# A change to a kernel

A Trainium2 kernel in raw Bass. Each change is traced through the code before it is run; then its result is given, and at the end why.

## The inputs

From the reference program:

~~~python
kernel_name = 'mk_adaln_ffn_d2_seqx_r4_f4bc80'
~~~

The reference program's inputs, by name, type and shape:

~~~text
x: float32 [32, 256, 256]
cond_8: float32 [32, 8]
L0_cond_W_up: float32 [8, 512, 256]
L0_cond_b_up: float32 [8, 512]
L0_cond_W_gate: float32 [8, 512, 256]
L0_cond_b_gate: float32 [8, 512]
L0_cond_W_down: float32 [8, 256, 512]
L0_cond_b_down: float32 [8, 256]
L0_ffn_attn_norm_w: float32 [256]
L0_ffn_ffn_norm_w: float32 [256]
L0_ffn_wq: float32 [256, 256]
L0_ffn_wk: float32 [64, 256]
L0_ffn_wv: float32 [64, 256]
L0_ffn_wo: float32 [256, 256]
L0_ffn_gate_w: float32 [8, 256]
L0_ffn_expert_w: float32 [8, 256, 256]
L1_cond_W_base: float32 [256, 256]
L1_cond_b_base: float32 [256]
L1_cond_As: float32 [8, 16, 256]
L1_cond_Bs: float32 [8, 256, 16]
L1_ffn_gate_w: float32 [16, 256]
L1_ffn_Wg: float32 [16, 512, 256]
L1_ffn_Wu: float32 [16, 512, 256]
L1_ffn_Wd: float32 [16, 256, 512]
L1_ffn_Ws_g: float32 [512, 256]
L1_ffn_Ws_u: float32 [512, 256]
L1_ffn_Ws_d: float32 [256, 512]
~~~

## The kernel

This version passes the check below. Parts that the changes do not touch are left out, as marked.

~~~python
from contextlib import ExitStack
import concourse.bass as bass
from concourse import mybir
F32 = mybir.dt.float32
F32R = mybir.dt.float32r
BF16 = mybir.dt.bfloat16
SP, PE = mybir.EngineType.SP, mybir.EngineType.PE
U32 = mybir.dt.uint32
ALU = mybir.AluOpType
ACT = mybir.ActivationFunctionType
AX_X = mybir.AxisListType.X
P = 128
B, S, D = 32, 256, 256
# ... lines 14 to 20 left out
        engine.wait_ge(semaphore, value)
def after(j, par):
    return (j, 1) if par == 0 else (j + 1, 0)
def before(j, par):
    return (j, 0) if par == 1 else (j - 1, 1)
def rolled(engine, first, body, last, written_out=1):
    first()
    body(0, 0, False, True)
    body(0, 1, True, True)
    with engine.Fori(1, PAIRS - written_out) as j:
        body(j, 0, True, True)
        body(j, 1, True, True)
    for j in range(PAIRS - written_out, PAIRS):
        body(j, 0, True, True)
        body(j, 1, True, j < PAIRS - 1)
    last()
def alone(engine):
    engine.nop(nofuse=True)
def exact_product(nc, out, lhs, rhs, start, stop):
    (lhs_hi, lhs_lo), (rhs_hi, rhs_lo) = lhs, rhs
    nc.tensor.matmul(out, lhs_hi, rhs_lo, start=start, stop=False)
    nc.tensor.matmul(out, lhs_lo, rhs_hi, start=False, stop=False)
    return nc.tensor.matmul(out, lhs_hi, rhs_hi, start=False, stop=stop)
NH, NKV, HD = 16, 4, 16
G = NH // NKV
VW = NKV * HD
# ... lines 47 to 60 stand in the diff
        self.norm = sb("at_norm", [P, KT])
        self.norm_q = sb("at_norm_q", [P, KT])
        self.wqk_raw = sb("wqk_raw", [P, KT, QB + 1, P])
        self.wqk_hi = sb("wqk_hi", [P, KT, QB + 1, P], F32R)
        self.wqk_lo = sb("wqk_lo", [P, KT, QB + 1, P], F32R)
        self.wv_raw = sb("wv_raw", [P, KT, VW])
        self.wv = sb("wv", [P, KT, 2 * VW], F32R)
        self.wo_raw = sb("wo_raw", [P, KT, D])
        self.wo_hi = sb("wo_hi", [P, KT, D], F32R)
        self.wo_lo = sb("wo_lo", [P, KT, D], F32R)
        self.norm2 = sb("norm2", [P, KT])
        self.gate_raw = sb("gate_raw", [P, KT, EM])
        self.gate = sb("gate", [P, KT, 2 * EM], F32R)
        self.earlier_raw = sb("earlier_raw", [P, P])
        self.earlier = sb("earlier", [P, P], BF16)
        self.ones = sb("ones", [P, P], BF16)
        self.iota = sb("expert_iota", [P, EM])
        self.region = sb("region", [P, EM])
        self.rules = sb("rules", [P, RULES])
        self.tile_index = sb("tile_index", [1, 3 * TILES0])
        self.own_row = sb("own_row", [P, EM])
# ... lines 82 to 88 stand in the diff
        def sb(name, shape, dt=F32):
            return ctx.enter_context(nc.sbuf_tensor(name, shape, dt))
        cond_sb = sb("cond_sb", [B, E0])
        cond_top = sb("cond_top", [B, 8])
        cond_arg = sb("cond_arg", [B, 8], U32)
        expert_col = sb("expert_col", [B, B])
        expert_t = sb("expert_t", [B, B])
        expert_row = sb("expert_row", [1, B], U32)
        ug_raw = [sb(f"ug_raw{p}", [P, UG + 2 * HT0]) for p in range(2)]
        dn_raw = [sb(f"dn_raw{p}", [P, DN + D]) for p in range(2)]
        x_raw = [sb(f"x_raw{p}", [P, KT, S]) for p in range(2)]
        ug_bias = [sb(f"ug_bias{p}", [P, 2 * HT0]) for p in range(2)]
        dn_bias = [sb(f"dn_bias{p}", [P, D]) for p in range(2)]
        ug_hi = [sb(f"ug_hi{p}", [P, UG], F32R) for p in range(2)]
        ug_lo = [sb(f"ug_lo{p}", [P, UG], F32R) for p in range(2)]
        dn_hi = [sb(f"dn_hi{p}", [P, DN], F32R) for p in range(2)]
        dn_lo = [sb(f"dn_lo{p}", [P, DN], F32R) for p in range(2)]
        x_hi = [sb(f"x_hi{p}", [P, KT, S], F32R) for p in range(2)]
        x_lo = [sb(f"x_lo{p}", [P, KT, S], F32R) for p in range(2)]
        act_up = [sb(f"act_up{q}", [P, 2, S]) for q in range(2)]
        hid = [sb(f"hid{q}", [P, 2, S]) for q in range(2)]
        hid_hi = [sb(f"hid_hi{p}", [P, HT0, S], F32R) for p in range(2)]
        hid_lo = [sb(f"hid_lo{p}", [P, HT0, S], F32R) for p in range(2)]
        c0_sb = [sb(f"c0_sb{p}", [P, TT, D]) for p in range(2)]
        ps_up = [ctx.enter_context(nc.psum_tensor(f"ps_up{q}", [P, 2, S], F32)) for q in range(2)]
        ps_gate = [ctx.enter_context(nc.psum_tensor(f"ps_gate{q}", [P, 2, S], F32)) for q in range(2)]
# ... lines 115 to 127 left out
        silu_done = sem("silu_done")
        hid_done = sem("hid_done")
        hid_hi_done = sem("hid_hi_done")
        hid_lo_done = sem("hid_lo_done")
        down_done = sem("down_done")
        c0_done = sem("c0_done")
        c0_out, c0_last = front.c0_out, front.c0_last
        WRITTEN_OUT = 6
        WEIGHTS = 20
        ug_part_hi = sem("ug_part_hi")
        ug_part_lo = sem("ug_part_lo")
        PARTS = 4
        def part_of_ug(tile, n):
            q, g = divmod(n, 2)
            return tile.rearrange("p (g k h) -> p g k h", g=2, k=KT)[:, g, :, 2 * q * P:2 * (q + 1) * P]
        def is_at(j, par, i):
            return isinstance(j, int) and 2 * j + par == i
        block = ctx.enter_context(nc.Block())
        @block.sync
        def _(sp):
            sp.dma_start(cond_sb[:], cond).then_inc(cond_in, 16)
            def load_x(j, par):
                i = 2 * j + par
                until(sp, x_hi_done, i - 1)
                alone(sp)
                until(sp, x_lo_done, i - 1)
                sp.dma_start(x_raw[par][:], x_t[bass.ds(i, 1)].rearrange("b p k s -> (b p) k s")).then_inc(x_in[par], 16)
# ... lines 155 to 161 stand in the diff
                return sp.value_load(expert_row[0:1, bass.ds(i, 1)], min_val=0, max_val=E0 - 1)
            def load_up_gate(j, par):
                i = 2 * j + par
                e = picked(i)
                until(sp, ug_hi_done, 2 * i - 2)
                alone(sp)
                until(sp, ug_lo_done, i - 1)
                sp.dma_start(ug_raw[par][:], w_ug[bass.ds(e, 1)].rearrange("e p n -> (e p) n")).then_inc(ug_in[par], 16)
            def load_down(j, par):
                i = 2 * j + par
                e = picked(i)
                until(sp, dn_hi_done, 2 * i - 2)
                alone(sp)
                until(sp, dn_lo_done, i - 1)
                sp.dma_start(dn_raw[par][:], w_dn[bass.ds(e, 1)].rearrange("e p n -> (e p) n")).then_inc(dn_in[par], 16)
            load_up_gate(0, 0)
            load_x(0, 1)
            load_up_gate(0, 1)
            load_down(0, 0)
            load_constants()
            load_up_gate(1, 0)
            load_x(1, 0)
            load_down(0, 1)
            load_up_gate(1, 1)
            load_x(1, 1)
            load_down(1, 0)
# ... lines 188 to 203 left out
            front.move_odd_heads(sp, 0, front.q_t[0])
            sp.wait_ge(c0_done, B)
            sp.dma_start(c0[B - 1:B].rearrange("b p t d -> (b p) t d"), c0_sb[1][:]).then_inc(c0_last, 16)
        @block.scalar
        def _(act):
            def x_high(j, par):
# ... lines 210 to 212 left out
                nc.scalar.activation(x_hi[par][:], x_raw[par][:], ACT.Copy).then_inc(x_hi_done, 1)
            def ug_high(j, par):
# ... lines 215 to 217 left out
                nc.scalar.activation(ug_hi[par][:], ug_raw[par][:, 0:UG], ACT.Copy).then_inc(ug_hi_done, 1)
                until(act, silu_done, 4 * i - 4)
                until(act, hid_done, 4 * i - 4)
                nc.scalar.activation(ug_bias[par][:], ug_raw[par][:, UG:UG + 2 * HT0], ACT.Copy).then_inc(ug_hi_done, 1)
            def silu(j, par, q):
                i = 2 * j + par
                act.wait_ge(ug_hi_done, 2 * i + 2)
                act.wait_ge(up_gate_done, 2 * i + q + 1)
                until(act, hid_done, 4 * i + 2 * q - 2)
                for m in range(2):
                    t = 2 * q + m
                    nc.scalar.activation(act_up[q][:, m, :], ps_up[q][:, m, :], ACT.Silu,
                                         bias=ug_bias[par][:, t:t + 1]).then_inc(silu_done, 1)
            def hid_high(j, par, q):
                i = 2 * j + par
                act.wait_ge(hid_done, 4 * i + 2 * q + 2)
                until(act, down_done, i - 1)
                nc.scalar.activation(hid_hi[par][:, 2 * q:2 * q + 2, :], hid[q][:], ACT.Copy).then_inc(hid_hi_done, 1)
            def dn_high(j, par):
                i = 2 * j + par
                act.wait_ge(dn_in[par], 16 * j + 16)
                until(act, down_done, i - 1)
                until(act, c0_done, i - 1)
                nc.scalar.activation(dn_hi[par][:], dn_raw[par][:, 0:DN], ACT.Copy).then_inc(dn_hi_done, 1)
                nc.scalar.activation(dn_bias[par][:], dn_raw[par][:, DN:DN + D], ACT.Copy).then_inc(dn_hi_done, 1)
            def first_ug_high():
                act.wait_ge(ug_in[0], 16)
                for n in range(PARTS):
                    nc.scalar.activation(part_of_ug(ug_hi[0][:], n), part_of_ug(ug_raw[0][:, 0:UG], n), ACT.Copy).then_inc(ug_hi_done if n == PARTS - 1 else ug_part_hi, 1)
                nc.scalar.activation(ug_bias[0][:], ug_raw[0][:, UG:UG + 2 * HT0], ACT.Copy).then_inc(ug_hi_done, 1)
            def weights_high(n):
# ... lines 249 to 255 stand in the diff
                elif n in (2, 4):
                    t = n // 2 - 1
                    act.wait_ge(at.w_hi_done, 1)
                    nc.scalar.activation(at.wqk_hi[:, t, 0:QB], at.wqk_raw[:, t, 0:QB], ACT.Copy, scale=at.norm_q[:, t:t + 1]).then_inc(at.w_hi_done, 1)
                    nc.scalar.activation(at.wqk_hi[:, t, QB], at.wqk_raw[:, t, QB], ACT.Copy, scale=at.norm[:, t:t + 1]).then_inc(at.w_hi_done, 1)
                elif n in (3, 5):
                    t = n // 2 - 1
                    nc.scalar.activation(at.wv[:, t, 0:VW], at.wv_raw[:, t], ACT.Copy, scale=at.norm[:, t:t + 1]).then_inc(at.w_hi_done, 1)
                    nc.scalar.activation(at.gate[:, t, 0:EM], at.gate_raw[:, t], ACT.Copy, scale=at.norm2[:, t:t + 1]).then_inc(at.w_hi_done, 1)
                elif n == 6:
                    nc.scalar.activation(at.wo_hi[:], at.wo_raw[:], ACT.Copy).then_inc(at.w_hi_done, 1)
            def first():
                x_high(0, 0)
                first_ug_high()
                x_high(0, 1)
            def body(j, par, has_prev, has_next):
                if has_next:
                    ug_high(*after(j, par))
                silu(j, par, 0)
                dn_high(j, par)
                silu(j, par, 1)
                hid_high(j, par, 0)
                if has_next and not (isinstance(j, int) and j == PAIRS - 1):
                    x_high(j + 1, par)
                if is_at(j, par, 30):
                    front.normalise(act, 1)
# ... lines 282 to 291 left out
                elif is_at(j, par, 30):
                    front.keep_q(act, 0, front.q_t[0])
            rolled(act, first, body, lambda: None, WRITTEN_OUT)
        @block.gpsimd
        def _(pool):
            def store(j, par):
                i = 2 * j + par
                pool.wait_ge(c0_done, i + 1)
                pool.dma_start(c0[bass.ds(i, 1)].rearrange("b p t d -> (b p) t d"), c0_sb[par][:]).then_inc(c0_out[par], 16)
# ... lines 301 to 309 left out
        def _(dve):
# ... lines 311 to 367 left out
            def weights_low(n):
                if n == 1:
                    nc.vector.memset(at.ones[:], 1.0).then_inc(at.w_lo_done, 1)
                elif n in (2, 3, 4, 5):
                    t = n // 2 - 1
                    dve.wait_ge(at.w_hi_done, 2 * n + 2)
                    if n % 2 == 0:
                        parts = ((at.wqk_lo[:, t, 0:QB], at.wqk_raw[:, t, 0:QB], at.norm_q, at.wqk_hi[:, t, 0:QB]),
                                 (at.wqk_lo[:, t, QB], at.wqk_raw[:, t, QB], at.norm, at.wqk_hi[:, t, QB]))
                    else:
                        parts = ((at.wv[:, t, VW:2 * VW], at.wv_raw[:, t], at.norm, at.wv[:, t, 0:VW]),
                                 (at.gate[:, t, EM:2 * EM], at.gate_raw[:, t], at.norm2, at.gate[:, t, 0:EM]))
                    for lo, raw, norm, hi in parts:
                        nc.vector.scalar_tensor_tensor(out=lo, in0=raw, scalar=norm[:, t:t + 1], in1=hi.bitcast(F32),
                                                       op0=ALU.mult, op1=ALU.subtract).then_inc(at.w_lo_done, 1)
                elif n == 6:
                    dve.wait_ge(at.w_hi_done, at.HIGHS)
                    nc.vector.tensor_tensor(at.wo_lo[:], at.wo_raw[:], at.wo_hi[:].bitcast(F32), ALU.subtract).then_inc(at.w_lo_done, 1)
# ... lines 386 to 415 left out
        def _(pe):
            def up_gate(j, par):
# ... lines 418 to 425 left out
                for q in range(2):
                    until(pe, hid_done, 4 * i - 2 + 2 * q)
                    until(pe, silu_done, 4 * i - 2 + 2 * q)
                    for g, ps in ((0, ps_up[q]), (1, ps_gate[q])):
# ... lines 430 to 433 left out
                        for m in range(2):
                            cols = slice((2 * q + m) * P, (2 * q + m + 1) * P)
# ... lines 436 to 439 left out
            def down(j, par):
# ... lines 441 to 447 left out
                for t in range(TT):
                    for h in range(HT0):
                        toks = slice(t * P, (t + 1) * P)
# ... lines 451 to 453 left out
            def body(j, par, has_prev, has_next):
                up_gate(j, par)
                if is_at(j, par, 29):
                    pe.wait_ge(at.const_in, 16 * at.LOADS)
                    pe.wait_ge(at.w_hi_done, at.HIGHS)
                    pe.wait_ge(at.w_lo_done, at.LOWS)
                    front.turn_norm(pe, 0, at.ident)
# ... lines 461 to 474 left out
MASKED = -1e30
# ... lines 476 to 487 left out
class Front:
    BATCHES = 2
    def __init__(self, nc, ctx, bank_ctx, sem, at, c0):
        def sb(name, shape, dt=F32):
            return ctx.enter_context(nc.sbuf_tensor(name, shape, dt))
        self.nc, self.at, self.c0 = nc, at, c0
# ... lines 494 to 502 left out
        self.q_t = [sb(f"q_t{n}", [P, G, S]) for n in range(self.BATCHES)]
        self.k_t = [sb(f"k_t{n}", [P, S]) for n in range(self.BATCHES)]
        self.v = [sb(f"v{n}", [P, TT, NKV, 32]) for n in range(self.BATCHES)]
# ... lines 506 to 529 left out
    def load(self, sp, b):
        until(sp, self.normed_done, 2 * b - 2)
        sp.dma_start(self.c0n[b % 2][:], self.c0[b:b + 1].rearrange("b p t d -> (b p) t d")).then_inc(self.c0n_in[b % 2], 16)
# ... lines 533 to 546 left out
    def normalise(self, act, b):
        act.wait_ge(self.rstd_done, b + 1)
        for t in range(TT):
            self.nc.scalar.activation(self.normed[:, t, :], self.c0n[b % 2][:, t, :], ACT.Copy, scale=self.rstd[:, t:t + 1]).then_inc(self.normed_done, 1)
    def turn_norm(self, pe, b, ident):
        until(pe, self.b_free, 2 * b)
        pe.wait_ge(self.normed_done, 2 * b + 2)
        for t in range(TT):
            for k in range(KT):
                last = self.nc.tensor.transpose(self.piece_b[:, k * S + t * P:k * S + (t + 1) * P], self.normed[:, t, k * P:(k + 1) * P], ident[:])
        last.then_inc(self.norm_t_done, 1)
    def norm_high(self, act, b):
        act.wait_ge(self.norm_t_done, b + 1)
        self.nc.scalar.activation(self.nt_hi[:].rearrange("p k s -> p (k s)"), self.piece_b[:], ACT.Copy).then_inc(self.nt_hi_done, 1)
# ... lines 561 to 564 left out
    def keys_values(self, pe):
        at, nt_hi, nt_lo = self.at, self.nt_hi, self.nt_lo
# ... lines 567 to 569 left out
        for t in range(TT):
            toks = slice(t * P, (t + 1) * P)
# ... lines 572 to 575 left out
    def keep_kv(self, dve, b, k_t, v):
# ... lines 577 to 579 left out
        self.nc.vector.tensor_scalar(k_t[:], self.piece_b[:, 0:S], self.at.one_rows[:], None, ALU.add)
        both = self.piece_b[:, S:512].rearrange("p (t a g d) -> p t g d a", t=TT, a=2, g=NKV)
# ... lines 582 to 585 left out
        at = self.at
# ... lines 587 to 591 left out
    def keep_q(self, act, b, q_t):
        act.wait_ge(self.queries_done, b + 1)
        self.nc.scalar.activation(q_t[:, 0:G:2, :], self.piece_a[:].rearrange("p (j s) -> p j s", j=2), ACT.Copy).then_inc(self.a_free, 1)
    def move_odd_heads(self, sp, b, q_t):
        for g in range(NKV):
            sp.dma_start(q_t[32 * g:32 * g + HD, 1:G:2, :], q_t[32 * g + HD:32 * g + HALF, 0:G:2, :]).then_inc(self.odd_heads_in[b % 2], 16)
def beside(nc, out, width, rows, toks, weights, start):
    hi, lo = rows
    nc.tensor.matmul(out, hi[:, 0, toks], weights[:, 0, :], start=start, stop=False)
    nc.tensor.matmul(out[:, 0:width], lo[:, 0, toks], weights[:, 0, 0:width], start=False, stop=False)
def beside_last(nc, out, width, rows, toks, weights):
    hi, lo = rows
    nc.tensor.matmul(out[:, 0:width], lo[:, 1, toks], weights[:, 1, 0:width], start=False, stop=False)
    return nc.tensor.matmul(out, hi[:, 1, toks], weights[:, 1, :], start=False, stop=True)
def attention_phase(nc, sem, c0, at, front, x, sums, sorted_rows, results, routes, shared, we_source, later_weights, shared_sources, ended):
    with ExitStack() as ctx:
        def sb(name, shape, dt=F32):
            return ctx.enter_context(nc.sbuf_tensor(name, shape, dt))
# ... lines 610 to 620 left out
        q_t = front.q_t + [sb(f"q_t{n}", [P, G, S]) for n in range(Front.BATCHES, 4)]
        k_t = front.k_t + [sb(f"k_t{n}", [P, S]) for n in range(Front.BATCHES, 4)]
        v = front.v + [sb(f"v{n}", [P, TT, NKV, 32]) for n in range(Front.BATCHES, 4)]
        neg_max = [sb(f"neg_max{q}", [P, NKV, G]) for q in range(2)]
        shift = [sb(f"shift{q}", [NH, P]) for q in range(2)]
        weights_diag1 = [sb(f"weights_diag1_{p}", [P, NKV, G * P]) for p in range(2)]
        weights_diag0 = sb("weights_diag0", [P, NKV, G * P])
        weights_full = sb("weights_full", [P, NKV, G * P])
        ot_sb = [sb(f"ot_sb{q}", [P, G, P]) for q in range(2)]
        rinv = [sb(f"rinv{q}", [P, G, NKV]) for q in range(2)]
# ... lines 631 to 637 left out
        top = sb("top", [P, 2 * TT, 8])
# ... lines 639 to 676 left out
        rows_sb = [q_t[n // 2][:, 2 * (n % 2):2 * (n % 2) + 2, :] for n in range(8)]
# ... lines 678 to 699 left out
        scores_done = sem("scores_done")
        max_done = sem("max_done")
        shift_in = [sem(f"shift_in{q}") for q in range(2)]
        turned_done = [sem(f"at_turned_done{g}") for g in range(NKV)]
# ... lines 704 to 733 left out
        WE_PARTS = 8
# ... lines 735 to 754 left out
        def slot(round_, g):
            return ring[(4 * round_ + g) % SLOTS]
# ... lines 757 to 776 left out
        def _(sp):
            def load_to_add(b):
# ... lines 779 to 781 left out
                sp.dma_start(c0r[b[1] % 2][:], c0[bass.ds(times(1, b, 0), 1)].rearrange("b p t d -> (b p) t d")).then_inc(c0r_in[b[1] % 2], 16)
# ... lines 783 to 786 left out
            def move_shift(b, q):
                sp.wait_ge(b_free, per_b(f"shift_q{q}", later(b, -q)) + 1)
                sp.dma_start(q_t[b[1] % 4][HD:P:32, :, q * P:(q + 1) * P], shift[q][:]).then_inc(shift_in[q], 16)
            def move_odd_heads(i):
                sp.wait_ge(a_free, per_a("q", i) + 1)
                front.move_odd_heads(sp, i[1] + 2, q_t[(i[1] + 2) % 4])
# ... lines 793 to 801 left out
            def load_later(n):
                if n < WE_PARTS:
                    sp.dma_start(part_of(routes.we, n), part_of(we_source, n)).then_inc(routes.we_in, 16)
                else:
                    dst, src, arrived = later_weights[n - WE_PARTS]
                    sp.dma_start(dst[:], src).then_inc(arrived, 16)
            def load_rows(s):
                if s == 0:
                    sp.wait_ge(turned_done[NKV - 1], 3 * (B - 1))
# ... lines 811 to 813 left out
                if s == 6:
                    sp.wait_ge(turned_done[NKV - 1], 3 * B)
# ... lines 816 to 851 left out
            for s in range(STEPS):
# ... lines 853 to 855 left out
                elif s == 4:
                    sp.wait_ge(values_done[1], NKV * (B - 1))
                    sp.dma_start(shared.raw_places[0], shared_sources[0]).then_inc(shared.raw_in, 16)
                elif s == 10:
                    sp.wait_ge(values_done[1], NKV * B)
                    for place, source in zip(shared.raw_places[1:], shared_sources[1:]):
                        sp.dma_start(place, source).then_inc(shared.raw_in, 16)
# ... lines 863 to 874 left out
        def _(pool):
# ... lines 876 to 879 left out
            def keep_earlier(b, q):
                tile = weights_diag1[b[1] % 2] if q else weights_diag0
                for g in range(NKV):
# ... lines 883 to 961 left out
        def _(act):
# ... lines 963 to 969 left out
            def exps(b, r, groups):
                tile = (weights_diag1[b[1] % 2], weights_diag0, weights_full)[r]
                for g in groups:
                    act.wait_ge(turned_done[g], times(3, b, r + 1))
                    nc.scalar.activation(tile[:, g, :], slot(2 * r, g)[:], ACT.Exp).then_inc(exp_done, 1)
# ... lines 975 to 977 left out
            def empty_values(i, q):
                act.wait_ge(values_done[q], times(NKV, later(i, -q), NKV))
                nc.scalar.activation(ot_sb[q][:].rearrange("p j s -> p (j s)"), piece_a[:], ACT.Copy).then_inc(a_free, 1)
            def h_high(i):
                act.wait_ge(h_t_done, times(1, i, -1))
                nc.scalar.activation(ht_hi[:].rearrange("p k s -> p (k s)"), piece_b[:], ACT.Copy).then_inc(ht_hi_done, 1)
            def out_high(i):
                act.wait_ge(out_t_done, times(1, i, 0))
                nc.scalar.activation(o_hi[:].rearrange("p k s -> p (k s)"), piece_b[:], ACT.Copy).then_inc(o_hi_done, 1)
            def keep_shift(i):
                act.wait_ge(max_t_done, times(2, i, 3))
                nc.scalar.activation(shift[1][:], piece_b[0:NH, 0:P], ACT.Copy).then_inc(b_free, 1)
            def body(i):
# ... lines 991 to 1018 left out
                if has_next:
                    front.keep_q(act, i[1] + 2, q_t[(i[1] + 2) % 4])
# ... lines 1021 to 1026 left out
                for part in weight_parts(i):
                    act.wait_ge(routes.we_in, 16 * WE_PARTS)
                    nc.scalar.activation(part_of(routes.we_hi, part), part_of(routes.we, part), ACT.Copy,
                                         scale=at.norm2[:, part // 4:part // 4 + 1]).then_inc(we_hi_done, 1)
            over_batches(body)
            def high(s):
                act.wait_ge(so_turned_done, s + 1)
                until(act, product_done, s - 2)
                nc.scalar.activation(t_hi[s % 3], turned[s % 3], ACT.Copy).then_inc(so_hi_done, 1)
            def keep(s):
                act.wait_ge(product_done, s + 1)
                until(act, stored[s % 4], 16 * (s // 4))
                nc.scalar.activation(done_sb[s % 4], product[s % 3], ACT.Copy).then_inc(so_kept_done, 1)
# ... lines 1040 to 1063 left out
        def _(dve):
            def maxima(b, r, g):
                dve.wait_ge(scores_done, times(12, b, 4 * r + g + 1))
                bank_ = slot(2 * r + 1, g)[:]
                if r < 2:
                    out, src = neg_max[1][:, g, 2 * r:2 * r + 2], bank_.rearrange("p (j s) -> p j s", j=2)
                else:
                    out, src = neg_max[0][:, g, :], bank_.rearrange("p (j s) -> p j s", j=G)
                nc.vector.tensor_reduce(out, src, AX_X, ALU.max, negate=True).then_inc(max_done, 1)
# ... lines 1073 to 1075 left out
            def by_head():
                return piece_a[:].rearrange("p (j g c) -> p j g c", j=G, g=NKV)
# ... lines 1078 to 1080 left out
            def divide(i, q):
                dve.wait_ge(rinv_done, times(2, later(i, -1), 2 if q else 1))
                out = o[:, q, :].rearrange("p (g j d) -> p j g d", g=NKV, j=G)
                nc.vector.tensor_tensor(out, by_head()[:, :, :, 0:HD], rinv[q][:].unsqueeze(3).broadcast_to([P, G, NKV, HD]), ALU.mult).then_inc(a_free, 1)
# ... lines 1085 to 1190 left out
            def place_a(n):
                passed, passed_jump = over_tiles(q_t[0], EARLY), over_tiles(q_t[1], EARLY)
# ... lines 1193 to 1476 left out
                    gains(s - 31)
                elif 33 <= s < 33 + 2 * EM:
                    move_rows(s - 33)
                shared.low(dve, s - 50)
        @block.tensor
        def _(pe):
            def ring_free(b_max, b_exp):
                until(pe, max_done, no_more_than(b_max, 12 * B))
                until(pe, exp_done, no_more_than(b_exp, 12 * B))
            def scores(i, r):
                b = later(i, 1)
                if r == 0:
                    ring_free(times(12, i, 12), times(12, i, 2))
                    until(pe, b_free, per_b("kv", later(i, -1)) + 1)
                    pe.wait_ge(odd_heads_in[(i[1] + 1) % 2], 16 * NKV * ((i[1] + 1) // 2 + 1))
                elif r == 1:
                    ring_free(times(12, i, 16), times(12, i, 4))
                else:
                    ring_free(times(12, i, 20), times(12, i, 8))
                n, q = b[1] % 4, 0 if r == 2 else 1
                keys = (q + 1) * P
                heads_ = range(2 * r, 2 * r + 2) if q else range(G)
                for c, j in enumerate(heads_):
                    for g in range(NKV):
                        rows = slice(32 * g, 32 * g + HD)
                        if r and c == 0 and g >= 2:
# ... lines 1503 to 1511 stand in the diff
                    pe.wait_ge(shift_in[1], times(16, i, 16))
                elif r == 1:
                    ring_free(times(12, i, 14), times(12, i, 4))
                    pe.wait_ge(shift_in[0], times(16, i, 16))
                else:
                    ring_free(times(12, i, 18), times(12, i, 8))
                n = i[1] % 4
                q, k = ((1, 1), (0, 0), (1, 0))[r]
                for g in range(NKV):
                    rows = slice(32 * g, 32 * g + HD + 1)
                    nc.tensor.matmul(slot(2 * r, g)[:], k_t[n][rows, k * P:(k + 1) * P], q_t[n][rows, :, q * P:(q + 1) * P],
                                     start=True, stop=True).then_inc(turned_done[g], 1)
            def take_a(name, i):
                until(pe, a_free, per_a(name, i))
            def take_b(name, i):
                until(pe, b_free, per_b(name, i))
            def values(i, q):
                b = later(i, -1) if q else i
                take_a(f"values_q{q}", i)
                if q:
                    pe.wait_ge(exp_done, times(12, b, 12))
                    pe.wait_ge(kept_done, times(8, b, 4))
                    parts = ((weights_diag1[b[1] % 2], 1), (weights_full, 0))
                else:
                    pe.wait_ge(kept_done, times(8, b, 8))
                    parts = ((weights_diag0, 0),)
                for c, (tile, k) in enumerate(parts):
                    for g in range(NKV):
# ... lines 1540 to 1543 left out
            def turn_max(i, q):
# ... lines 1545 to 1547 left out
                nc.tensor.transpose(piece_b[0:NH, 0:P], neg_max[q][:].rearrange("p g j -> p (g j)"), at.ident[:]).then_inc(max_t_done, 1)
            def heads(i, q):
                take_a(f"heads_q{q}", i)
                for j in range(G):
                    last = nc.tensor.transpose(piece_a[:, j * P:(j + 1) * P], ot_sb[q][:, j, :], at.ident[:])
                last.then_inc(heads_done, 1)
            def turn_rows(src):
                for t in range(TT):
                    for k in range(KT):
                        last = nc.tensor.transpose(piece_b[:, k * S + t * P:k * S + (t + 1) * P], src[:, t, k * P:(k + 1) * P], at.ident[:])
# ... lines 1558 to 1578 left out
            def project_out(i):
                take_a("out_proj", i)
                pe.wait_ge(b_free, per_b("out_t", later(i, -1)) + 1)
                for t in range(TT):
                    toks = slice(t * P, (t + 1) * P)
# ... lines 1584 to 1599 left out
            def gate(i, first):
# ... lines 1601 to 1603 left out
                for t in range(TT):
                    toks = slice(t * P, (t + 1) * P)
# ... lines 1606 to 1652 left out
            pe.wait_ge(at.const_in, 16 * at.LOADS)
            pe.wait_ge(at.w_hi_done, at.HIGHS)
            pe.wait_ge(at.w_lo_done, at.LOWS)
            over_batches(body)
            def turn_tile(s):
# ... lines 1658 to 1664 left out
                for c in range(2):
                    for k in range(KT):
                        last = nc.tensor.transpose(turned[s % 3][:, c, k, :], rows_sb[s % 8][:, c, k * P:(k + 1) * P], at.ident[:])
# ... lines 1668 to 1719 left out
        def sb(name, shape, dt=F32):
            return ctx.enter_context(nc.sbuf_tensor(name, shape, dt))
# ... lines 1722 to 1731 left out
class SharedWeights:
    PARTS = 8
    def __init__(self, nc, ctx, sem):
        def sb(name, shape, dt=F32):
            return ctx.enter_context(nc.sbuf_tensor(name, shape, dt))
# ... lines 1737 to 1743 left out
        self.cond = sb("lo_cond", [ER, B])
# ... lines 1745 to 1759 left out
    def high(self, act, n):
        if 0 <= n < self.PARTS:
            if n == 0:
                act.wait_ge(self.raw_in, 16 * 4)
            self.nc.scalar.activation(self.parts[n][0], self.raw[n], ACT.Copy).then_inc(self.hi_done, 1)
# ... lines 1765 to 1779 left out
class Selection:
    SETS = ((0, 2), (2, 3), (3, 4))
    ROUNDS = CAP // 8
    def __init__(self, nc, ctx, sem, logits, slot_row, slot_weight):
        def sb(name, shape, dt=F32):
            return ctx.enter_context(nc.sbuf_tensor(name, shape, dt))
# ... lines 1786 to 1789 left out
        self.top = sb("tk_top", [P, TT, 2 * GB])
# ... lines 1791 to 1797 left out
        self.at = sb("at", [P, GROUPS, CAP], U32)
        self.rows = sb("rows", [P, GROUPS, CAP])
# ... lines 1800 to 1810 left out
        first, last = self.SETS[s]
# ... lines 1812 to 1830 left out
    def turn(self, pe, s, bank, ident):
        pe.wait_ge(self.soft_step[s], 5)
        for g in range(self.count(s)):
            for t in range(TT):
                last = self.nc.tensor.transpose(bank[:, g, t * P:(t + 1) * P], self.scores[:, t, g * P:(g + 1) * P], ident[:])
        last.then_inc(self.turned_done[s], 1)
    def keep(self, act, s, bank):
        act.wait_ge(self.turned_done[s], 1)
        first, last = self.SETS[s]
        self.nc.scalar.activation(self.work[:, first:last, :], bank[:, 0:last - first, :], ACT.Copy).then_inc(self.work_set[s], 1)
    def own(self, s):
        return enumerate(range(*self.SETS[s]))
    def best(self, dve, s, r):
        eight = slice(8 * r, 8 * r + 8)
# ... lines 1845 to 1851 left out
    def find(self, dve, s, r):
        eight = slice(8 * r, 8 * r + 8)
# ... lines 1854 to 1856 left out
    def replace(self, dve, s, r):
        eight = slice(8 * r, 8 * r + 8)
# ... lines 1859 to 1866 left out
    def slots(self, dve, s):
        first, last = self.SETS[s]
        n = last - first
        own = slice(first, last)
# ... lines 1871 to 1873 left out
        self.nc.vector.tensor_tensor(self.rows[:, own], self.at[:, own], self.row0[:, own].unsqueeze(2).broadcast_to([P, n, CAP]), ALU.add).then_inc(self.rows_done[s], 1)
        dve.wait_ge(self.rows_done[s], 1)
        for g in range(first, last):
            self.nc.vector.transpose(self.rows_t[:, g, :], self.rows[:, g, :]).then_inc(self.rows_done[s], 1)
# ... lines 1878 to 1881 left out
class FirstExpert:
# ... lines 1883 to 1899 left out
    def high(self, act, n):
        if n == 0:
            act.wait_ge(self.gu_in, 16)
        self.nc.scalar.activation(self.part(self.gu_hi, n), self.part(self.gu_raw, n), ACT.Copy).then_inc(self.gu_hi_part if n < 3 else self.gu_hi_done, 1)
# ... lines 1904 to 1922 left out
def lora_shared_phase(nc, sem, sums, results, routes, shared, x1, ident, hs, logits, out, out_out, ended, slot_row, slot_weight, first_row, first_expert, first_weights):
    with ExitStack() as ctx:
        def sb(name, shape, dt=F32):
            return ctx.enter_context(nc.sbuf_tensor(name, shape, dt))
        def bank(name, shape):
            return ctx.enter_context(nc.psum_tensor(name, shape, F32))
        cond_sb, wb_sb, bb_sb, b_raw = shared.cond, shared.wb, shared.bb, shared.b_raw
# ... lines 1930 to 2001 left out
        def _(sp):
# ... lines 2003 to 2019 left out
            def body(j, par, has_prev, has_next):
# ... lines 2021 to 2024 left out
                if is_at(j, par, 20):
                    sp.dma_start(chosen.row0[:], first_row).then_inc(chosen.row0_in, 16)
                    for dst, source, arrived in first_weights:
                        sp.dma_start(dst, source).then_inc(arrived, 16)
# ... lines 2029 to 2077 left out
        def _(act):
            def b_high(j, par):
# ... lines 2080 to 2082 left out
                nc.scalar.activation(b_hi[:], b_scaled[:], ACT.Copy).then_inc(b_hi_done, 1)
            def weff_high(j, par):
# ... lines 2085 to 2087 left out
                nc.scalar.activation(weff_hi[:], weff[:], ACT.Copy).then_inc(weff_hi_done, 1)
            def x1_high(j, par):
# ... lines 2090 to 2092 left out
                nc.scalar.activation(xt_hi[:], turned[:], ACT.Copy).then_inc(xt_hi_done, 1)
            def hs_high(j, par):
# ... lines 2095 to 2098 left out
                nc.scalar.activation(ht_hi[par][:], turned[:], ACT.Copy).then_inc(ht_hi_done, 1)
# ... lines 2100 to 2104 left out
            def hidden_high(j, par, q):
# ... lines 2106 to 2108 left out
                nc.scalar.activation(hid_hi[par][q][:], hid[q][:], ACT.Copy).then_inc(hid_hi_done, 1)
# ... lines 2110 to 2308 left out
        def _(pe):
# ... lines 2310 to 2313 left out
            def turn_x1(j, par):
# ... lines 2315 to 2317 left out
                for t in range(TT):
                    for k in range(KT):
                        last = nc.tensor.transpose(turned[:, k, t * P:(t + 1) * P], x1_sb[par][:, t, k * P:(k + 1) * P], ident[:])
                last.then_inc(xt_done, 1)
            def lora(j, par):
# ... lines 2323 to 2327 left out
                for k in range(KT):
                    c = slice(k * P, (k + 1) * P)
                    last = exact_product(nc, side[:, k, :], (a_hi[:, c], a_lo[:, c]), (b_hi[:], b_lo[:]), True, True)
                last.then_inc(lora_done, 1)
            def cond(j, par):
# ... lines 2333 to 2339 left out
                for t in range(TT):
                    toks = slice(t * P, (t + 1) * P)
# ... lines 2342 to 2345 left out
            def turn_hs(j, par):
                i = 2 * j + par
                pe.wait_ge(hs_done, i + 1)
                for t in range(TT):
                    for k in range(KT):
                        last = nc.tensor.transpose(turned[:, k, t * P:(t + 1) * P], hs_sb[par][:, t, k * P:(k + 1) * P], ident[:])
                last.then_inc(ht_done, 1)
            def route(j, par):
# ... lines 2354 to 2356 left out
                for t in range(TT):
                    toks = slice(t * P, (t + 1) * P)
# ... lines 2359 to 2371 left out
            def slices(ps, g, par, q):
                for m in range(2):
                    cols = slice((2 * q + m) * P, (2 * q + m + 1) * P)
# ... lines 2375 to 2378 left out
            def down(j, par, t):
# ... lines 2380 to 2383 left out
                toks = slice(t * P, (t + 1) * P)
# ... lines 2385 to 2389 left out
            def first():
                lora(0, 0)
                turn_x1(0, 0)
                cond(0, 0)
                lora(0, 1)
                turn_hs(0, 0)
            def body(j, par, has_prev, has_next):
# ... lines 2397 to 2403 left out
                if has_next:
                    cond(*after(j, par))
                if is_at(j, par, B - 1):
                    chosen.turn(pe, 2, cond_ps, ident)
# ... lines 2408 to 2414 left out
                for body_, s in TURNS.items():
                    if is_at(j, par, body_):
                        chosen.turn(pe, s, cond_ps, ident)
# ... lines 2418 to 2421 left out
def experts_phase(nc, sem, hs_rows, slot_row, slot_weight, w_gu, w_dn, first_expert, eo, ident, out_rows, out_out):
# ... lines 2423 to 2426 left out
    with ExitStack() as ctx:
        def sb(name, shape, dt=F32):
            return ctx.enter_context(nc.sbuf_tensor(name, shape, dt))
# ... lines 2430 to 2484 left out
        def _(sp):
            def load(e):
# ... lines 2487 to 2491 left out
                sp.dma_start(dn_raw[:], w_dn[bass.ds(e, 1)].rearrange("e p n -> (e p) n")).then_inc(dn_in, 16)
# ... lines 2493 to 2532 left out
        def _(act):
            def gu_high(j, par):
# ... lines 2535 to 2537 left out
                nc.scalar.activation(gu_hi[par][:], gu_raw[:], ACT.Copy).then_inc(gu_hi_done, 1)
            def dn_high(j, par):
# ... lines 2540 to 2542 left out
                nc.scalar.activation(dn_hi[par][:], dn_raw[:], ACT.Copy).then_inc(dn_hi_done, 1)
            def xt_high(j, par, c):
                n = 2 * (2 * j + par) + c
                until(act, gate_up_done, 4 * n - 4)
                for k in range(KT):
                    act.wait_ge(xt_done, 2 * n + k + 1)
                    nc.scalar.activation(xt_hi[c][:, k, :], turned[k][:], ACT.Copy).then_inc(xt_hi_done, 1)
# ... lines 2550 to 2554 left out
            def hid_high(j, par, c, f):
# ... lines 2556 to 2558 left out
                nc.scalar.activation(hid_hi[c][:, f, :], hid[f % 2][:], ACT.Copy).then_inc(hid_hi_done, 1)
            def weigh(j, par, c):
# ... lines 2561 to 2564 left out
                for m in range(CT):
                    act.wait_ge(down_done, 2 * n + m // 2 + 1)
                    nc.scalar.activation(eo[c][:, m, :], down_ps[m // 2][:, m % 2, :], ACT.Copy,
# ... lines 2568 to 2656 left out
        def _(pe):
            def turn(j, par, c):
# ... lines 2659 to 2662 left out
                for k in range(KT):
                    for m in range(CT):
                        last = nc.tensor.transpose(turned[k][:, m * P:(m + 1) * P], toks[c][:, m, k * P:(k + 1) * P], ident[:])
                    last.then_inc(xt_done, 1)
            def gate_up(j, par, c, f):
# ... lines 2668 to 2677 left out
                cols = slice(f * P, (f + 1) * P)
# ... lines 2679 to 2683 left out
            def down(j, par, c):
# ... lines 2685 to 2690 left out
                for m in range(CT):
                    if m % 2 == 0:
                        until(pe, eo_done, CT * (n - 1) + m + 2)
                    cols = slice(m * P, (m + 1) * P)
# ... lines 2695 to 2709 left out
                    if c == 0 or has_next:
                        turn(*chunk_after(j, par, c))
                    gate_up(j, par, c, 2)
                    gate_up(j, par, c, 3)
            by_expert(pe, first, body, lambda: down(EPAIRS - 1, 1, 1))
def block_program(nc, t):
    with ExitStack() as ctx:
        def sem(name):
            return ctx.enter_context(nc.semaphore(name))
        def scratch(name, shape, dt=F32):
            return nc.dram_tensor(name, shape, dt).ap()
        c0 = scratch("c0", [B, P, TT, D])
        sums = scratch("sums", [B, P, TT, D])
        sorted_rows = scratch("sorted_rows", [SORTED, D])
        results = scratch("results", [TILES0 * P, D])
        x1 = scratch("x1", [B, P, TT, D])
        hs = scratch("hs", [B, S, D])
        rows = "b s d -> (b s) d"
        moe_w_in, expert_gu_in, expert_d_in = (sem(n) for n in ("moe_w_in", "expert_gu_in", "expert_d_in"))
        at = AttentionConstants(nc, ctx, sem)
        passing, passing_later = [], []
        def passing_sem(name):
            passing.append(nc.alloc_semaphore(name))
            return passing[-1]
        def passing_later_sem(name):
            passing_later.append(nc.alloc_semaphore(name))
# ... lines 2736 to 2742 stand in the diff
        slot_row = ctx.enter_context(nc.sbuf_tensor("slot_row", [P, GROUPS, CAP], U32))
        slot_weight = ctx.enter_context(nc.sbuf_tensor("slot_weight", [P, GROUPS, CAP], F32))
        out_out = [sem(f"sh_out_out{n}") for n in range(3)]
        with ExitStack() as weights_ctx:
            routes.hold_weights(nc, weights_ctx)
            shared = SharedWeights(nc, weights_ctx, sem)
            attention_phase(nc, passing_later_sem, c0, at, front, t["x"], sums, sorted_rows, results, routes, shared,
                            t["moe_w"], [*((dst, t[n], shared.const_in) for dst, n in ((shared.b_raw, "lora_b"), (shared.wb, "w_base"), (shared.bb, "b_base"), (shared.cond, "cond_er")))],
                            [t[n] for n in ("shared_gu", "shared_d", "lora_a", "route_w")], passing)
            front_banks.close()
            first_expert = FirstExpert(nc, weights_ctx, sem, routes, expert_gu_in, expert_d_in)
            lora_shared_phase(nc, sem, sums, results, routes, shared, x1, at.ident, hs, logits, t["out"], out_out, passing_later, slot_row, slot_weight, t["first_row"],
                              first_expert, ((first_expert.gu_raw, t["expert_gu"][0], expert_gu_in), (first_expert.dn_raw, t["expert_d"][0], expert_d_in)))
            experts_phase(nc, sem, hs.rearrange(rows), slot_row, slot_weight, t["expert_gu"], t["expert_d"], first_expert, front.q_t, at.ident, t["out"].rearrange(rows), out_out)
def lay_out(inputs):
    import numpy as np
    a = {n: np.asarray(v) for n, v in inputs.items()}
    def by_rows(w):
        w = np.swapaxes(w, -1, -2)
        w = w.reshape(w.shape[:-2] + (w.shape[-2] // P, P, w.shape[-1]))
        return np.swapaxes(w, -3, -2).reshape(w.shape[:-3] + (P, -1))
    def to_all(v):
        return np.broadcast_to(v, (P,) + v.shape)
    def by_slice(b):
        return b.reshape(E0, HT0, P).transpose(0, 2, 1)
    x = a["x"]
    L0, F0, C1, F1 = "L0_cond_", "L0_ffn_", "L1_cond_", "L1_ffn_"
    eye = np.eye(P, dtype=np.float32)
    later = np.arange(P)[None, :] > np.arange(P)[:, None]
    q_rows = a[F0 + "wq"].reshape(NKV, QB, HALF, D).swapaxes(0, 1)
    k_rows = np.zeros((1, NKV, HALF, D), np.float32)
    k_rows[0, :, 0:HD] = a[F0 + "wk"].reshape(NKV, HD, D)
    d = {
        "x_t": x.reshape(B, S, KT, P).transpose(0, 3, 2, 1),
        "x": x.reshape(B, TT, P, D).transpose(0, 2, 1, 3),
        "w_ug": np.concatenate([by_rows(a[L0 + "W_up"]), by_rows(a[L0 + "W_gate"]),
                                by_slice(a[L0 + "b_up"]), by_slice(a[L0 + "b_gate"])], 2),
        "w_dn": np.concatenate([by_rows(a[L0 + "W_down"]), np.broadcast_to(a[L0 + "b_down"][:, None], (E0, P, D))], 2),
        "cond": a["cond_8"],
        "attn_norm_w": a[F0 + "attn_norm_w"].reshape(KT, P).T,
        "ffn_norm_w": a[F0 + "ffn_norm_w"].reshape(KT, P).T,
        "w_qk": by_rows(np.concatenate([q_rows, k_rows], 0).reshape(-1, D)).reshape(P, KT, QB + 1, P),
        "one_rows": (np.arange(P) % HALF == HD).astype(np.float32).reshape(P, 1),
        "w_v": by_rows(a[F0 + "wv"]).reshape(P, KT, VW),
        "w_o": by_rows(a[F0 + "wo"]).reshape(P, KT, D),
        "moe_gate_w": by_rows(a[F0 + "gate_w"]).reshape(P, KT, EM),
        "moe_w": by_rows(a[F0 + "expert_w"].reshape(EM * D, D)).reshape(P, KT, EM * D),
        "cond_er": np.repeat(a["cond_8"].T, ER // E0, axis=0),
        "w_base": by_rows(a[C1 + "W_base"]).reshape(P, KT, D),
        "b_base": to_all(a[C1 + "b_base"]),
        "lora_a": a[C1 + "As"].reshape(ER, D),
        "lora_b": a[C1 + "Bs"].transpose(0, 2, 1).reshape(ER, D),
        "route_w": by_rows(a[F1 + "gate_w"]),
        "shared_gu": np.concatenate([by_rows(a[F1 + "Ws_g"]), by_rows(a[F1 + "Ws_u"])], 1),
        "shared_d": by_rows(a[F1 + "Ws_d"]),
# ... lines 2798 to 2804 stand in the diff
        "rules": to_all(np.concatenate([P * np.arange(64), np.tril(np.ones((EM, EM))).reshape(-1)]).astype(np.float32)),
        "tile_index": np.concatenate([np.arange(TILES0), 8.0 ** (np.arange(TILES0) % 8), 1024.0 ** (np.arange(TILES0) % 2)]).astype(np.float32)[None],
        "own_row": np.repeat(np.arange(P, dtype=np.float32)[:, None], EM, axis=1),
        "first_row": np.repeat(S * np.arange(B, dtype=np.float32).reshape(GROUPS, GB).T, E1, axis=0),
    }
    return {n: np.ascontiguousarray(v) for n, v in d.items()}
def kernel(**inputs):
    import concourse.bacc as _bacc
    from concourse import mybir as _mybir
    from concourse.bass_utils import run_bass_kernel_spmd as _run
    nc = _bacc.Bacc("TRN2", target_bir_lowering=False, num_devices=1)
    arrays, t = {}, {}
    for name, a in lay_out(inputs).items():
        arrays[f"in_{name}"] = a
        t[name] = nc.dram_tensor(f"in_{name}", a.shape, _mybir.dt.from_np(a.dtype), kind="ExternalInput").ap()
    t["out"] = nc.dram_tensor("out", [B, S, D], F32, kind="ExternalOutput").ap()
    block_program(nc, t)
    r = _run(nc, [arrays], core_ids=[0])
    return r.results[0]["out"]
~~~

## The check

Each version is built for the chip and then run in the instruction-level simulator with its race detector on. The run must end, and the outputs must be finite and agree with the reference within bounds. A version can fail by a data race, a semaphore race, a deadlock, NaN or inf, wrong values, a read of memory that it has not written, or a refusal by the build. The simulator fills memory that was never written with NaN and refuses most reads of bytes that still belong to an earlier tile.

## Change 1, to the kernel above

~~~diff
--- before.py
+++ after.py
@@ -47,14 +47,14 @@
 HALF = 2 * HD
 QB = G // 2
 class AttentionConstants:
-    LOADS = 15
+    LOADS = 16
     HIGHS = 5 + 4 * KT
     LOWS = 2 + 4 * KT
     def __init__(self, nc, ctx, sem):
         def sb(name, shape, dt=F32):
             return ctx.enter_context(nc.sbuf_tensor(name, shape, dt))
         self.ident = sb("at_ident", [P, P])
-        self.identb = sb("at_identb", [P, P], BF16)
+        self.placeb = sb("at_placeb", [P, NKV, P], BF16)
         self.mask = sb("at_mask", [P, P])
         self.one_rows = sb("one_rows", [P, 1])
         self.maskb = sb("maskb", [P, G, P], BF16)
@@ -82,7 +82,7 @@
         self.const_in = sem("at_const_in")
         self.w_hi_done = sem("at_w_hi_done")
         self.w_lo_done = sem("at_w_lo_done")
-def cond_ffn_phase(nc, sem, x_t, w_ug, w_dn, cond, c0, at, front, norm_w, w_qk, one_rows, w_v, w_o, ident_in, mask_in, route_consts):
+def cond_ffn_phase(nc, sem, x_t, w_ug, w_dn, cond, c0, at, front, norm_w, w_qk, one_rows, w_v, w_o, ident_in, mask_in, place_in, route_consts):
     UG = 2 * KT * H0
     DN = HT0 * D
     with ExitStack() as ctx:
@@ -155,7 +155,7 @@
             load_x(0, 0)
             sp.wait_ge(cond_max, 6)
             def load_constants():
-                for dst, src in ((at.wqk_raw, w_qk), (at.one_rows, one_rows), (at.wv_raw, w_v), (at.wo_raw, w_o), (at.norm, norm_w), (at.ident, ident_in), (at.mask, mask_in),
+                for dst, src in ((at.wqk_raw, w_qk), (at.one_rows, one_rows), (at.wv_raw, w_v), (at.wo_raw, w_o), (at.norm, norm_w), (at.ident, ident_in), (at.mask, mask_in), (front.q_t[1][:, 0:2, :], place_in),
                                  *zip((at.norm2, at.gate_raw, at.earlier_raw, at.iota, at.region, at.rules, at.tile_index, at.own_row), route_consts)):
                     sp.dma_start(dst[:], src).then_inc(at.const_in, 16)
             def picked(i):
@@ -249,7 +249,7 @@
                 if n == 0:
                     act.wait_ge(at.const_in, 16 * at.LOADS)
                     nc.scalar.activation(at.norm_q[:], at.norm[:], ACT.Copy, scale=HD ** -0.5).then_inc(at.w_hi_done, 1)
-                    nc.scalar.activation(at.identb[:], at.ident[:], ACT.Copy).then_inc(at.w_hi_done, 1)
+                    nc.scalar.activation(at.placeb[:].rearrange("p n c -> p (n c)"), front.q_t[1][:, 0:2, :].rearrange("p j s -> p (j s)"), ACT.Copy).then_inc(at.w_hi_done, 1)
                 elif n == 1:
                     nc.scalar.activation(at.maskb[:], at.mask[:].unsqueeze(1).broadcast_to([P, G, P]), ACT.Copy).then_inc(at.w_hi_done, 1)
                     nc.scalar.activation(at.earlier[:], at.earlier_raw[:], ACT.Copy).then_inc(at.w_hi_done, 1)
@@ -1503,9 +1503,14 @@
                             until(pe, exp_done, no_more_than(times(12, i, 4 * r + g - 1), 12 * B))
                         nc.tensor.matmul(slot(2 * r + 1, g)[:, c * keys:(c + 1) * keys], q_t[n][rows, j, q * P:(q + 1) * P], k_t[n][rows, 0:keys],
                                          start=(c == 0), stop=False)
-                for g in range(NKV):
-                    out = slot(2 * r + 1, g)[:].rearrange("p (c s) -> p c s", s=keys)[:, :, q * P:(q + 1) * P]
-                    nc.tensor.matmul(out, at.identb[:], at.maskb[:, 0:len(heads_), :], start=False, stop=True).then_inc(scores_done, 1)
+                for n in range(NKV):
+                    left_ = (NKV - n) * 32
+                    for g in range(NKV):
+                        rows = slice(32 * g, 32 * g + 32)
+                        out = slot(2 * r + 1, g)[:].rearrange("p (c s) -> p c s", s=keys)[:, :, q * P + 32 * n:(q + 1) * P]
+                        last = nc.tensor.matmul(out, at.placeb[rows, n, :], at.maskb[rows, 0:len(heads_), 0:left_], start=False, stop=(n == NKV - 1))
+                        if n == NKV - 1:
+                            last.then_inc(scores_done, 1)
             def turned_scores(i, r):
                 if r == 0:
                     ring_free(times(12, i, 10), times(12, i, 0))
@@ -2736,7 +2741,7 @@
             return passing_later[-1]
         front_banks = ExitStack()
         front = Front(nc, ctx, front_banks, passing_later_sem, at, c0)
-        cond_ffn_phase(nc, passing_sem, t["x_t"], t["w_ug"], t["w_dn"], t["cond"], c0, at, front, t["attn_norm_w"], t["w_qk"], t["one_rows"], t["w_v"], t["w_o"], t["ident"], t["causal"],
+        cond_ffn_phase(nc, passing_sem, t["x_t"], t["w_ug"], t["w_dn"], t["cond"], c0, at, front, t["attn_norm_w"], t["w_qk"], t["one_rows"], t["w_v"], t["w_o"], t["ident"], t["causal"], t["place"],
                        [t[n] for n in ("ffn_norm_w", "moe_gate_w", "earlier", "expert_iota", "region", "rules", "tile_index", "own_row")])
         routes = Routes(nc, ctx, moe_w_in)
         logits = ctx.enter_context(nc.sbuf_tensor("route_logits", [P, TT, B * E1], F32))
@@ -2798,7 +2803,8 @@
         "expert_gu": np.concatenate([by_rows(a[F1 + "Wg"]), by_rows(a[F1 + "Wu"])], 2),
         "expert_d": by_rows(a[F1 + "Wd"]),
         "ident": eye,
-        "causal": np.where(later, MASKED, 0.0).astype(np.float32),
+        "causal": np.where(np.arange(P)[None, :] > np.arange(P)[:, None] % 32, MASKED, 0.0).astype(np.float32),
+        "place": (np.arange(P)[:, None, None] % 32 + 32 * np.arange(NKV)[None, :, None] == np.arange(P)[None, None, :]).astype(np.float32).reshape(P, 2, S),
         "expert_iota": to_all(np.arange(EM, dtype=np.float32)),
         "earlier": later.astype(np.float32),
         "region": to_all(REGION * np.arange(EM, dtype=np.float32)),
~~~

### Trace

1. The hunks in order.
   - `LOADS` goes from 15 to 16. `identb` [P, P] BF16 becomes `placeb` [P, NKV, P] BF16.
   - `cond_ffn_phase` gains `place_in`.
   - `load_constants` gains one DMA, into `front.q_t[1][:, 0:2, :]`, counted on `at.const_in`.
   - `weights_high(0)` converts that staging area into `placeb`, one increment of `w_hi_done`.
   - `scores` replaces four 128-row mask matmuls with sixteen 32-row ones into the same banks `slot(2r+1, g)`, with `scores_done` on the last four.
   - The call passes `t["place"]`.
   - `lay_out` changes `causal` and adds `place`.

2. Load count. The first tuple now holds wqk, one_rows, wv, wo, norm, ident, mask and place, which is 8. The zip gives norm2, gate_raw, earlier_raw, iota, region, rules, tile_index and own_row, also 8. That makes 16 DMAs at 16 each, 256 in all, and `act.wait_ge(at.const_in, 16 * at.LOADS)` asks for 256. Only the full total is awaited, so engine completions out of order do no harm. Closed.

3. Shapes of the staging. `place` is built as (P, 4, 128) and reshaped to (P, 2, 256), 512 floats per partition. The destination `q_t[1][:, 0:2, :]` is [P, 2, S], also 512. The activation reads it as `p (j s)` and writes `placeb` as `p (n c)`, both flat at 512, so flat index 128n + c is preserved. Planes 0 and 1 of G = 4 are adjacent, so the merge is a plain run. ScalarE reads F32 and writes BF16 in SBUF, and 0 and 1 are exact. Legal.

4. Does anything else use `q_t[1]` while it holds the constants? Its printed writers are `keep_q` on ScalarE, `move_odd_heads` and `move_shift` on SP, and the later row loads. The cond phase prints `front.keep_q(act, 0, front.q_t[0])` and `front.move_odd_heads(sp, 0, front.q_t[0])`, both on slot 0.
   A `keep_q` into slot 1 comes later on the ScalarE queue, which the Trainium skill (PSUM page) gives as strict FIFO. The odd-head DMA waits for `a_free`, incremented by that `keep_q`. The shift DMA waits for a `b_free` from still later work. `keep_q` also waits for `queries_done`, which PE raises for slot 1 only after its own wait for `at.w_hi_done` at `at.HIGHS`; reads therefore precede overwrites.

5. Do leftover constants in `q_t[1]` reach a result? `scores` reads rows `32g : 32g+HD` and `turned_scores` reads `32g : 32g+HD+1`. Even planes come from `keep_q`, rows 0 to 15 of odd planes from the odd-head DMA, and row 16 of each group from the shift DMA. Rows 17 to 31 are outside both slices. Plane 1 is overwritten wherever it is read. Closed.

6. `w_hi_done` count. `weights_high(0)` made two increments (norm_q, identb) and still makes two (norm_q, placeb). `HIGHS` = 5 + 4*KT = 13 stands, and so do the VectorE waits `2 * n + 2`. PE waits for `at.HIGHS` before `over_batches(body)`, so `placeb` and `maskb` are written before the first mask matmul.
   Other users of `identb` or `at.mask` could only stand in lines left out; the printed transposes use `at.ident`.

7. Values of the mask. Before, out[m, c] gained MASKED where c > m.
   Now `placeb[k, n, m]` is 1 where k%32 + 32n == m. With rows 32g..32g+31 the product is out[m, 32n+c'] += maskb[32g + (m-32n), c'] for m in 32n..32n+31, and zero on other m. `maskb[k, c']` is MASKED where c' > k%32, hence where 32n+c' > m.
   - n = 0: columns 0..127, rows 0..31, masked where c > m.
   - n = 2: `left_` is 64, columns 64..127, rows 64..95.
   - n = 3: `left_` is 32, columns 96..127, rows 96..127.

   Columns left of 32n in block n are never above the diagonal, so skipping them is right. Each (m, c) above the diagonal is hit once. MASKED is finite, so 0 times it is a signed zero and no NaN arises.

8. Output shapes. For r = 0 and 1, q = 1, keys = 256, two heads: view [p, 2, 256], slice `128+32n : 256`, width 128-32n = `left_`. For r = 2, q = 0, keys = 128, four heads: view [p, 4, 128], slice `32n : 128`, the same width. The moving operand is [32, heads, left_], at most 512 columns. All outputs stay in one bank. Closed.

9. Does `for n in range(NKV)` damage the batch slot `n`? `n, q = b[1] % 4, ...` is read by the q_t/k_t matmuls, which all precede the new loop. Inside it only the new `n` is meant, and nothing follows in `scores`. The next call sets `n` again. Harmless.

10. Accumulation bits. The first matmul at c = 0 has start set and clears the bank's bits; at c = 1 it overwrites its own columns. Every column the mask touches has then been written by a score matmul, so `start=False` adds. `stop` has no effect on the hardware.

11. Row tiles and banks. The Trainium skill (PSUM page) warns that two TensorE writes from different row tiles of one tiling mode into one bank × quadrant at the same time collide. Scores for g use rows 32g..32g+15, row tile g, into `slot(2r+1, g)`. The new matmuls use rows 32g..32g+31, the same tile g, into the same slot. Neighbouring instructions with another g go to another bank. Start partitions 0, 32, 64 and 96 are legal and both operands share them. Had any g crossed to another slot this would fail; the common index `g` in `rows` and `slot` closes it.

12. Can `scores_done` be met by the wrong increment? `maxima` waits for `4 * r + g + 1` on one semaphore, a partial count. The increments at n = 3 now come from four different row tiles, in issue order g = 0, 1, 2, 3. If tile 1 could finish before tile 0, the wait for g = 0 could be met early, a semaphore race. `turned_done` is split by g for its row-tiled matmuls, which raises the question.
    The Trainium skill (TensorE page) says matmuls on different row groups overlap but start and end strictly in program order. By that rule increment 4r+g+1 belongs to g. `load_rows` likewise waits only for `turned_done[NKV - 1]`. Closed by the rule, though this remains the thinnest point.

13. Counts and bank reuse. Increments per `scores` call remain 4, so 12 per batch, as `times(12, b, ...)` needs. The bank is released by `max_done`, whose read follows the last mask matmul of that g. `ring_free` before the first write is untouched.

14. Space. `placeb` costs 1024 bytes per partition against 256, so growth is 768 bytes. The total cannot be formed from the printed lines. The staging in `q_t[1]` avoids a further 2048 bytes.

15. Forecast. No fault was found in counts, shapes, values or banks. The riskiest new access is VectorE's read of a score bank after a partial count of `scores_done` fed by four row tiles, closed by in-order matmul completion together with `last.then_inc(scores_done, 1)` in g order. Behind it stands the reuse of `q_t[1]`, closed by PE's wait for `at.HIGHS`, the wait of `keep_q` for `queries_done`, and `a_free`. A pass is expected.

Verdict before the run: it passes the check (chance of passing: 74 in 100).

### Result

The version passed the check. It also gave the right result on a Trainium2 chip.

## Why change 1 passed

A near version was refused by the build:

~~~text
AssertionError: ran out of SBUF while allocating tensor ex_hid_lo1 (dt.float32r[128, 4, 512]); need 8192B, have 6432B (base=222912, top=229344)
  line 2828, in kernel: block_program(nc, t)
  line 2762, in block_program: experts_phase(nc, sem, hs.rearrange(rows), slot_row, slot_weight, t["expert_gu"], t["expert_d"], first_expert, front.q_t, at.ident, t["out"].rearrange(rows), out_out)
  line 2452, in experts_phase: hid_lo = [sb(f"ex_hid_lo{c}", [P, HT1, CN], F32R) for c in range(2)]
  line 2435, in sb: return ctx.enter_context(nc.sbuf_tensor(name, shape, dt))
~~~

From that version to this one:

~~~diff
--- before.py
+++ after.py
@@ -55,5 +55,4 @@
             return ctx.enter_context(nc.sbuf_tensor(name, shape, dt))
         self.ident = sb("at_ident", [P, P])
-        self.place = sb("at_place", [P, NKV, P])
         self.placeb = sb("at_placeb", [P, NKV, P], BF16)
         self.mask = sb("at_mask", [P, P])
@@ -157,5 +156,5 @@
             sp.wait_ge(cond_max, 6)
             def load_constants():
-                for dst, src in ((at.wqk_raw, w_qk), (at.one_rows, one_rows), (at.wv_raw, w_v), (at.wo_raw, w_o), (at.norm, norm_w), (at.ident, ident_in), (at.mask, mask_in), (at.place, place_in),
+                for dst, src in ((at.wqk_raw, w_qk), (at.one_rows, one_rows), (at.wv_raw, w_v), (at.wo_raw, w_o), (at.norm, norm_w), (at.ident, ident_in), (at.mask, mask_in), (front.q_t[1][:, 0:2, :], place_in),
                                  *zip((at.norm2, at.gate_raw, at.earlier_raw, at.iota, at.region, at.rules, at.tile_index, at.own_row), route_consts)):
                     sp.dma_start(dst[:], src).then_inc(at.const_in, 16)
@@ -251,5 +250,5 @@
                     act.wait_ge(at.const_in, 16 * at.LOADS)
                     nc.scalar.activation(at.norm_q[:], at.norm[:], ACT.Copy, scale=HD ** -0.5).then_inc(at.w_hi_done, 1)
-                    nc.scalar.activation(at.placeb[:], at.place[:], ACT.Copy).then_inc(at.w_hi_done, 1)
+                    nc.scalar.activation(at.placeb[:].rearrange("p n c -> p (n c)"), front.q_t[1][:, 0:2, :].rearrange("p j s -> p (j s)"), ACT.Copy).then_inc(at.w_hi_done, 1)
                 elif n == 1:
                     nc.scalar.activation(at.maskb[:], at.mask[:].unsqueeze(1).broadcast_to([P, G, P]), ACT.Copy).then_inc(at.w_hi_done, 1)
@@ -2806,5 +2805,5 @@
         "ident": eye,
         "causal": np.where(np.arange(P)[None, :] > np.arange(P)[:, None] % 32, MASKED, 0.0).astype(np.float32),
-        "place": (np.arange(P)[:, None, None] % 32 + 32 * np.arange(NKV)[None, :, None] == np.arange(P)[None, None, :]).astype(np.float32),
+        "place": (np.arange(P)[:, None, None] % 32 + 32 * np.arange(NKV)[None, :, None] == np.arange(P)[None, None, :]).astype(np.float32).reshape(P, 2, S),
         "expert_iota": to_all(np.arange(EM, dtype=np.float32)),
         "earlier": later.astype(np.float32),
~~~

The change could most easily have broken on SBUF space. The near version kept the fp32 source of `placeb` in its own tensor, `self.place = sb("at_place", [P, NKV, P])`, which is 4 * 128 * 4 = 2048 bytes per partition. It is entered on the outer context, so it is still held when `experts_phase` allocates. The message reports that `ex_hid_lo1` needs 8192 bytes and has 6432, which is 1760 short. Dropping the 2048 bytes leaves 288 to spare at that allocation.

The passing version lands the constant in `front.q_t[1][:, 0:2, :]`, a tensor that already exists. The loan is safe because every constant load is awaited by `act.wait_ge(at.const_in, 16 * at.LOADS)`, and ScalarE copies it out before its later `keep_q` into that slot, which waits for `queries_done`, raised by PE only after its wait for `at.w_hi_done` at `at.HIGHS`. In plane 1, rows 17 to 31 of each group keep constants, since `keep_q` writes only the even planes, but the score reads stop at `32 * g + HD + 1`.

The split mask also holds: `rows` and `slot(2 * r + 1, g)` share `g`, so neighbouring row tiles write different banks. The in-order completion of matmuls, stated by the skill's TensorE page, keeps the partial counts of `scores_done` tied to their `g`.

The trace in hindsight. The forecast was right. Steps 4, 11 and 12 decided it: the loan of `q_t[1]`, one bank per row tile, and in-order matmul completion behind `scores_done`. Step 14 named the 2048 bytes saved but could not form the total; the message shows that saving was necessary, since the near version fell 1760 bytes short. One statement is incomplete: step 4's list of printed writers of `q_t[1]` leaves out `place_a`, which takes `q_t[1]` for `passed_jump`, and `experts_phase`, which receives `front.q_t` as `eo` and writes `eo[c]` in `weigh`; both come in later phases and do no harm. Step 4 also rests partly on left-out lines for where the first `keep_q` into slot 1 stands, and step 6 on left-out lines for any remaining use of `identb`; the pass settles that no missing name is met. The run on the chip gave the right result, which agrees with steps 11 and 12 but does not by itself prove the order on every schedule.

To carry over. When a change adds a constant that needs an fp32 staging copy in a kernel near its SBUF limit, count how long that copy stays allocated into later phases. If it borrows an existing tensor instead, check that its conversion is ordered before that tensor's first real write and that no later read touches leftover bytes.
